# A change to a kernel

A Trainium2 kernel in raw Bass. Each change is traced through the code before it is run; then its result is given, and at the end why.

## The inputs

From the reference program:

~~~python
kernel_name = 'mk_prb_d1_jaxref_r4_1e84d6'
_drawn_inputs = setup_inputs
def setup_inputs(seed: int=0):
    np.random.seed(seed)
    _w = jnp.asarray
    def _L0_attn_setup():
        import jax, jax.numpy as jnp
        import numpy as np
        N_HEADS = 16
        HEAD_DIM = 64
        ROPE_THETA = 10000.0
        EPS = 1e-06
        def _rmsnorm(x, w):
            rms = jnp.sqrt(jnp.mean(jnp.square(x), axis=-1, keepdims=True) + EPS)
            return x / rms * w
        def _rope(x, cos, sin):
            x1, x2 = jnp.split(x, 2, axis=-1)
            return jnp.concatenate([x1 * cos - x2 * sin, x1 * sin + x2 * cos], axis=-1)
        key = jax.random.key(seed)
        ks = jax.random.split(key, 3)
        B, T, C = (2, 512, 256)
        x = jax.random.normal(ks[0], (B, T, C), dtype=jnp.float32)
        wqkv = jax.random.normal(ks[1], (3 * N_HEADS * HEAD_DIM, C), dtype=jnp.float32) * C ** (-0.5)
        wo = jax.random.normal(ks[2], (C, N_HEADS * HEAD_DIM), dtype=jnp.float32) * (N_HEADS * HEAD_DIM) ** (-0.5)
        q_norm_w = jnp.ones((HEAD_DIM,), dtype=jnp.float32)
        k_norm_w = jnp.ones((HEAD_DIM,), dtype=jnp.float32)
        return {'x': x, 'wqkv': wqkv, 'wo': wo, 'q_norm_w': q_norm_w, 'k_norm_w': k_norm_w}
    _L0_attn_in = _L0_attn_setup()
    def _L0_ffn_setup():
        import jax, jax.numpy as jnp
        import numpy as np
        B, S, H, E = (2, 2048, 256, 8)
        SCALE = 0.5
        key = jax.random.key(seed)
        k1, k2 = jax.random.split(key)
        x = jax.random.normal(k1, (B, S, H), dtype=jnp.float32)
        gate_w = jax.random.normal(k2, (E, H), dtype=jnp.float32) * 0.02
        coeff = SCALE * (1.0 + 0.05 * jnp.arange(E, dtype=jnp.float32))
        expert_w = coeff[:, None, None] * jnp.eye(H, dtype=jnp.float32)
        return {'x': x, 'gate_w': gate_w, 'expert_w': expert_w}
    _L0_ffn_in = _L0_ffn_setup()
    _d = {'L0_attn_x': _L0_attn_in['x'], 'L0_attn_wqkv': _L0_attn_in['wqkv'], 'L0_attn_wo': _L0_attn_in['wo'], 'L0_attn_q_norm_w': _L0_attn_in['q_norm_w'], 'L0_attn_k_norm_w': _L0_attn_in['k_norm_w'], 'L0_ffn_gate_w': _L0_ffn_in['gate_w'], 'L0_ffn_expert_w': _L0_ffn_in['expert_w']}
    _x0 = _d['L0_attn_x']
    _d['L0_attn_x'] = jax.random.normal(jax.random.fold_in(jax.random.key(seed), 1), (16, 512, 256), dtype=_x0.dtype)
    del _x0
    return _d
def setup_inputs(seed=0):
    import zlib
    import numpy as np
    out = dict(_drawn_inputs(seed))
    spreads = {'L0_attn_q_norm_w': (1.0, 0.6), 'L0_attn_k_norm_w': (1.0, 0.6)}
    factors = {}
    for name, (base, spread) in spreads.items():
        noise = np.random.default_rng([zlib.crc32(name.encode()), seed]).standard_normal(out[name].shape)
        drawn = base * np.exp(spread * noise) if base else spread * noise
        out[name] = jnp.asarray(drawn.astype(out[name].dtype))
    for name, factor in factors.items():
        out[name] = (out[name] * factor).astype(out[name].dtype)
    return out
~~~

## The kernel

This version passes the check below. Parts that the changes do not touch are left out, as marked.

~~~python
# ... lines 1 to 4 stand in the diff
from concourse.alu_op_type import AluOpType as ALU
ACT = mybir.ActivationFunctionType
AX = mybir.AxisListType
F32 = mybir.dt.float32
# ... lines 9 to 14 stand in the diff
HEADS_OF_PAIR = 2
PAIRS = HEADS // HEADS_OF_PAIR
SCALE = D ** -0.5
RMS_EPS = 1e-6
LN_EPS = 1e-5
# ... lines 20 to 30 stand in the diff
    def __call__(self, sem, by=1):
        self.n[sem] = self.n.get(sem, 0) + by
        return self.n[sem]
def block_program(nc, x, wqkv_t, wo_t, norm_w, rope_cos, rope_sin, expert_t, out):
    B, T, C = x.shape
    NT = T // P
    NC = C // P
# ... lines 38 to 44 stand in the diff
        def sb(name, shape, dt=F32):
            return ctx.enter_context(nc.sbuf_tensor(name, shape, dt))
# ... lines 47 to 53 stand in the diff
        nw = sb("nw", [P, 2, D])
# ... lines 55 to 67 stand in the diff
        ln_rstd = sb("ln_rstd", [P, NT])
# ... lines 69 to 75 stand in the diff
        qk_rot = sb("qk_rot", [P, NT, 2 * PW])
# ... lines 77 to 87 left out
        row_inv = sb("row_inv", [P, NT, 2, D])
# ... lines 89 to 94 stand in the diff
        ps_o = ctx.enter_context(nc.psum_tensor("ps_o", [P, 512], F32))
        s_consts_dve = sem("s_consts_dve")
        s_iota_dve = sem("s_iota_dve")
        s_pool_self = sem("s_pool_self")
# ... lines 99 to 104 left out
        s_x_free = sem("s_x_free")
# ... lines 106 to 109 left out
        s_xt_hi = sem("s_xt_hi")
        s_xt_lo = sem("s_xt_lo")
# ... lines 112 to 115 left out
        s_products = sem("s_products")
# ... lines 117 to 125 left out
        s_prob_t = sem("s_prob_t")
# ... lines 127 to 129 left out
        s_o = sem("s_o")
# ... lines 131 to 143 stand in the diff
            return u % PAIRS
        def batch_of(u):
            return u // PAIRS
        def gate_cols(u):
            return E if pair_of(u) == 0 else 0
        def tile(t):
            return slice(t * P, (t + 1) * P)
        def width(k):
# ... lines 152 to 176 stand in the diff
            cols = PAIRS * 3 * PW // 2
# ... lines 178 to 187 stand in the diff
                             (t_sin[:, :, 0, :], rope_sin)):
                sp.dma_start(dst, src).then_inc(s_consts_dve, 16)
            for n, (dst, src) in enumerate(weight_chunks()):
                if n >= 2:
# ... lines 192 to 223 stand in the diff
            def rotate(u, t):
                cos, sin, rot = [y.rearrange("p (h two d) -> p h two d", two=2, d=D // 2)
                                 for y in (qk_cos[:, t % 2, :], qk_sin[:, t % 2, :], qk_rot[:, t, :])]
                pool.wait_ge(s_products, NT * u + t + 1)
# ... lines 228 to 230 left out
            def scale(u, ts):
                pool.wait_ge(s_sums, NT * u + ts[-1] + 1)
                pool.tensor_tensor(rms_inv[:, ts[0]:ts[-1] + 1, :], ss[:, ts[0]:ts[-1] + 1, :], neg_half[:, :, :],
                                   ALU.pow).then_inc(s_pool_self, 1)
                pool.wait_ge(s_pool_self, seen(s_pool_self))
                for t in ts:
# ... lines 237 to 242 stand in the diff
                        pool.wait_ge(s_qk_t, 2 * (u + 1))
                    rotate(u + 1, 0)
                    rotate(u + 1, 1)
                    scale(u + 1, (0, 1))
                    rotate(u + 1, 2)
                    rotate(u + 1, 3)
# ... lines 249 to 254 stand in the diff
        @block.scalar
        def _(act):
# ... lines 257 to 263 stand in the diff
                n = NT * u + t
# ... lines 265 to 268 left out
                if gate:
                    act.activation(scores_g[:, t, :], ps_g[qkv_bank(u, t)][:, 0:E], ACT.Copy).then_inc(s_gate, 1)
                act.activation(v[:, u % 3, t, :], ps[:, 2 * PW:3 * PW], ACT.Copy).then_inc(s_v, 1)
            def take_qk(u):
                for n, dst in enumerate((k_t, q_t)):
                    act.wait_ge(s_qk_t, 2 * u + n + 1)
                    act.activation(dst[:, 0, :], ps_g[qk_bank(u, n)][:, :], ACT.Copy).then_inc(s_qk_hi, 1)
            def softmax(u, k):
                i, w, n = ITEMS[k], width(k), NT * u + k
                act.wait_ge(s_max, n + 1)
                for h in range(HEADS_OF_PAIR):
                    r = act.activation(prob[:, n % 2, h, 0:w], ps_s[:, h, 0:w], ACT.Exp, bias=neg_max[:, i, h:h + 1],
                                       scale=1.0, accum_out=row_sum[:, u % 2, i, h:h + 1])
                    r.then_inc(s_prob, 1)
            def take_pt(u, k):
                i, w = ITEMS[k], width(k)
                act.wait_ge(s_pt, NT * u + k + 1)
                act.activation(prob_t[:, :, 0:i + 1, tile(i)], ps_p[:, :, 0:w].rearrange("p h (j q) -> p h j q", q=P),
                               ACT.Copy).then_inc(s_prob_t, 1)
            def take_inverse(u):
                act.wait_ge(s_inv_ps, u + 1)
                if u >= 1:
                    act.wait_ge(s_o_n, u)
                act.activation(inv_t[:, :], ps_g[g_bank(u + 1, "inv")][:, :], ACT.Copy).then_inc(s_inv_t, 1)
# ... lines 293 to 299 stand in the diff
                    softmax(u, 0)
                if live(u + 1):
# ... lines 302 to 304 left out
                if live(u):
                    softmax(u, 1)
# ... lines 307 to 326 stand in the diff
        @block.tensor
        def _(pe):
            until = [(), (), ()]
            def bank(i, *released):
                for sem, n in until[i]:
                    pe.wait_ge(sem, n)
                until[i] = released
                return ps_g[i]
            def product(ps, lhs, rhs, parts):
                for c in parts:
                    for a, b in TERMS:
                        r = pe.matmul(ps, lhs(a, c), rhs(b, c), start=(c == parts[0] and (a, b) == TERMS[0]),
                                      stop=(c == parts[-1] and (a, b) == TERMS[-1]))
                return r
            def transpose_xn(b):
                pe.wait_ge(s_xn_pe, b + 1)
# ... lines 343 to 349 stand in the diff
                at = E - gate + pair_of(u) * 3 * PW
# ... lines 351 to 369 stand in the diff
                r.then_inc(s_proj, 1)
            def transpose_qk(u):
                pe.wait_ge(s_scaled, u + 1)
                for n in range(2):
                    ps = bank(qk_bank(u, n), (s_qk_lo, 2 * u + n + 1))
                    for t in range(NT):
                        r = pe.transpose(ps[:, tile(t)], qk_rot[:, t, tile(1 - n)], ident[:, :])
                    r.then_inc(s_qk_t, 1)
            def scores(u, k):
# ... lines 379 to 383 left out
                for m, (a, b) in enumerate(TERMS):
                    for h in range(HEADS_OF_PAIR):
                        rows = slice(h * D, (h + 1) * D)
                        pe.matmul(ps_s[:, h, 0:w], q_t[rows, a, tile(i)], k_t[rows, b, 0:w],
                                  start=(m == 0), stop=(m == 2))
                for h in range(HEADS_OF_PAIR):
                    r = pe.matmul(ps_s[:, h, tile(i)], ident_b[:, :], mask_b[:, :], start=False, stop=True,
                                  skip_group_check=True)
                r.then_inc(s_scores, 1)
            def transpose_probs(u, k):
                n = NT * u + k
                pe.wait_ge(s_prob, 2 * (n + 1))
                if n >= 1:
                    pe.wait_ge(s_prob_t, n)
                for h in range(HEADS_OF_PAIR):
# ... lines 399 to 414 stand in the diff
                for i in range(NT):
                    r = pe.transpose(ps[:, tile(i)], row_inv[:, i, :, :].rearrange("p h d -> p (h d)"),
# ... lines 417 to 422 stand in the diff
                    transpose_probs(u - 1, 3)
                if live(u + 1):
                    qkv(u + 1, 0)
                    qkv(u + 1, 1)
                    qkv(u + 1, 2)
# ... lines 428 to 456 stand in the diff
            for u in units:
                unit(u)
        @block.vector
        def _(dve):
            seen = Seen(dve)
            def own(r):
                r.then_inc(s_dve_self, 1)
                dve.wait_ge(s_dve_self, seen(s_dve_self))
            def row_stats(b):
# ... lines 466 to 470 left out
                for t in range(NT):
                    r = dve.bn_aggr(ln_mv[:, t, :], ln_stat[:, t, :])
                own(r)
# ... lines 474 to 492 stand in the diff
                    r = dve.max(top[:, t, :], scores_g[:, t, :])
                own(r)
                for t in range(NT):
# ... lines 496 to 504 stand in the diff
                if n >= 2:
                    dve.wait_ge(s_rot, n - 1)
                src = ps_g[qkv_bank(u, t)][:, gate:gate + 2 * PW].rearrange("p (n h d) -> p n h d", n=2, h=2)
# ... lines 508 to 510 left out
                r.then_inc(s_products, 1)
                dve.tensor_reduce(ss[:, t, :], qk_sq[:, t % 2, :, :], AX.X, ALU.add).then_inc(s_sums, 1)
            def take_qk(u):
                for n, dst in enumerate((k_t, q_t)):
                    dve.wait_ge(s_qk_hi, 2 * u + n + 1)
                    dve.tensor_tensor(dst[:, 1, :], ps_g[qk_bank(u, n)][:, :], dst[:, 0, :].bitcast(F32), ALU.subtract)\
                        .then_inc(s_qk_lo, 1)
            def row_max(u, k):
                i, w = ITEMS[k], width(k)
                dve.wait_ge(s_scores, NT * u + k + 1)
                dve.tensor_reduce(neg_max[:, i, :], ps_s[:, :, 0:w], AX.X, ALU.max, negate=True).then_inc(s_max, 1)
# ... lines 522 to 526 left out
            def normalise_o(u):
                dve.wait_ge(s_inv_t, u + 1)
                dve.wait_ge(s_o, u + 1)
                dve.tensor_tensor(o_n[:, :], ps_o[:, :], inv_t[:, :], ALU.mult).then_inc(s_o_n, 1)
            def take_o(u):
# ... lines 532 to 558 stand in the diff
                if live(u + 1):
# ... lines 560 to 562 left out
                if live(u):
# ... lines 564 to 575 stand in the diff
                    if pair_of(u) == STATS_PAIR:
# ... lines 577 to 592 stand in the diff
            own(dve.tensor_scalar(nw[:, 0, :], nw[:, 0, :], SCALE * D, None, ALU.mult))
            for table in (t_cos, t_sin):
                own(dve.tensor_copy(table[:, :, 1, :], table[:, :, 0, :]))
                for t in range(NT):
                    dve.tensor_tensor(table[:, t, :, :], table[:, t, :, :], nw[:, :, :], ALU.mult)
            for n, (dst, src) in enumerate(weight_chunks()):
                dve.wait_ge(w_loaded[n % 2], 16 * (n // 2 + 1))
                w = staged[:, (n % 2) * chunk:(n % 2) * chunk + src.free_size()]
                own(dve.tensor_copy(dst[:, 0, :], w))
# ... lines 602 to 607 stand in the diff
def rope_tables(T, half):
    f = np.float32
    expo = (np.arange(0, 2 * half, 2, dtype=f) / f(2 * half)).astype(np.float64)
    inv = (1.0 / (10000.0 ** expo).astype(f).astype(np.float64)).astype(f)
    ang = (np.arange(T, dtype=f)[:, None] * inv).astype(np.float64)
    return np.cos(ang).astype(f), np.sin(ang).astype(f)
def kernel(**inputs):
# ... lines 615 to 617 left out
    B, T, C = x.shape
# ... lines 619 to 621 left out
    wo_t = np.asarray(inputs["L0_attn_wo"]).reshape(C, PAIRS, 2 * D).transpose(2, 1, 0)
# ... lines 623 to 625 left out
    expert_t = np.asarray(inputs["L0_ffn_expert_w"]).reshape(-1, C, ncp, P).transpose(3, 2, 0, 1)
# ... lines 627 to 637 left out
    args = [nc.dram_tensor(k, a.shape, mybir.dt.from_np(a.dtype), kind="ExternalInput").ap() for k, a in arrays.items()]
    args.append(nc.dram_tensor("out", x.shape, F32, kind="ExternalOutput").ap())
# ... lines 640 to 642 left out
~~~

## The check

Each version is built for the chip and then run in the instruction-level simulator with its race detector on. The run must end, and the outputs must be finite and agree with the reference within bounds. A version can fail by a data race, a semaphore race, a deadlock, NaN or inf, wrong values, a read of memory that it has not written, or a refusal by the build. The simulator fills memory that was never written with NaN and refuses most reads of bytes that still belong to an earlier tile.

## Change 1, to the kernel above

~~~diff
--- before.py
+++ after.py
@@ -1,4 +1,5 @@
 from contextlib import ExitStack
+from functools import lru_cache
 import numpy as np
 import concourse.bass as bass
 from concourse import mybir
@@ -9,6 +10,7 @@
 F32R = mybir.dt.float32r
 BF16 = mybir.dt.bfloat16
 U32 = mybir.dt.uint32
+I32 = mybir.dt.int32
 P = 128
 HEADS = 16
 D = 64
@@ -20,11 +22,12 @@
 MASKED = -1e30
 TERMS = ((0, 0), (0, 1), (1, 0))
 ITEMS = (1, 3, 2, 0)
-USES = ("qkv0", "qkv1", "qkv2", "qkv3", "inv", "proj", "experts0", "xt0", "xt1", "kt", "qt", "experts1")
+GROUP = 2
 STATS_PAIR = 4
 NORM_PAIR = 5
 XT_PAIR = 6
 START_PAIR = 7
+CHOOSE_PAIR = 0
 class Seen:
     def __init__(self, eng):
         self.eng, self.n = eng, {}
@@ -38,7 +41,10 @@
     E = expert_t.shape[2]
     PW = 2 * D
     U = B * PAIRS
-    assert PW == P and E == PAIRS and C == 2 * P and T == 512
+    G = B // GROUP
+    GT = GROUP * NT
+    NS = GT + E - 1
+    assert PW == P and E == PAIRS and C == 2 * P and T == 512 and B % GROUP == 0 and GROUP == 2
     x_rows = x.rearrange("b (t p) c -> b p t c", p=P)
     out_rows = out.rearrange("b (t p) c -> b p t c", p=P)
     with ExitStack() as ctx:
@@ -47,7 +53,6 @@
         def sem(name):
             return ctx.enter_context(nc.semaphore(name))
         w_qkv = sb("w_qkv", [P, 2, NC, E + PAIRS * 3 * PW], F32R)
-        w_exp = sb("w_exp", [P, 2, NC, E, C], F32R)
         w_out = sb("w_out", [P, 2, PAIRS, C], F32R)
         t_cos = sb("t_cos", [P, NT, 2, D])
         t_sin = sb("t_sin", [P, NT, 2, D])
@@ -55,13 +60,17 @@
         ident = sb("ident", [P, P])
         ident_b = sb("ident_b", [P, P], BF16)
         mask_b = sb("mask_b", [P, P], BF16)
-        expert_no = sb("expert_no", [P, E])
-        expert_no_i = sb("expert_no_i", [P, E], mybir.dt.int32)
+        counts_i = sb("counts_i", [P, NS], I32)
+        tile_no = sb("tile_no", [P, NS])
+        thresholds = sb("thresholds", [P, GT])
+        tri_b = sb("tri_b", [P, P], BF16)
+        ones_b = sb("ones_b", [P, P], BF16)
+        before = sb("before", [P, E, E])
         neg_half = sb("neg_half", [P, 2, 4])
         xin = sb("xin", [P, NT, C])
-        xn = sb("xn", [P, NT, C])
-        acc = sb("acc", [P, 2, NT, C])
-        xn_t = sb("xn_t", [P, 2, 2, NC, T], F32R)
+        xn = sb("xn", [P, GROUP, NT, C])
+        acc = sb("acc", [P, 4, NT, C])
+        xn_t = sb("xn_t", [P, 2, NC, T], F32R)
         ln_stat = sb("ln_stat", [P, NT, 6])
         ln_mv = sb("ln_mv", [P, NT, 2])
         ln_ve = sb("ln_ve", [P, NT])
@@ -69,7 +78,25 @@
         top = sb("top", [P, NT, 8])
         top_i = sb("top_i", [P, NT, 8], U32)
         chosen = sb("chosen", [P, NT])
-        onehot = sb("onehot", [P, NT, E])
+        onehot = sb("onehot", [P, GT, E])
+        onehot_b = sb("onehot_b", [P, (GT + 1) * E], BF16)
+        rank = sb("rank", [P, GT + 1, E])
+        filled = sb("filled", [P, E, GT])
+        tiles_of_e = sb("tiles_of_e", [P, E])
+        earlier = sb("earlier", [P, E, E])
+        first_tile = sb("first_tile", [P, E])
+        end_tile = sb("end_tile", [P, E])
+        passed = sb("passed", [P, NS, E])
+        tile_expert = sb("tile_expert", [P, NS])
+        tile_expert_i = sb("tile_expert_i", [P, 2, NS], I32)
+        slot_of_e = sb("slot_of_e", [P, GT, E])
+        slot = sb("slot", [P, GT])
+        slot_i = sb("slot_i", [P, 2, GT], U32)
+        w_tile = sb("w_tile", [P, 2, 2, NC, C], F32R)
+        x_rows_s = sb("x_rows_s", [P, 2, C])
+        x_cols_s = sb("x_cols_s", [P, 2, 2, NC, P], F32R)
+        y_rows_s = sb("y_rows_s", [P, 2, C])
+        y_back = sb("y_back", [P, NT, C])
         scores_g = sb("scores_g", [P, NT, E])
         qk_cos = sb("qk_cos", [P, 2, 2 * PW])
         qk_sin = sb("qk_sin", [P, 2, 2 * PW])
@@ -89,6 +116,9 @@
         inv_t = sb("inv_t", [P, T])
         o_n = sb("o_n", [P, T])
         o_t = sb("o_t", [P, 2, 4, T], F32R)
+        w_dram = nc.dram_tensor("w_dram", [E, P, 2, NC, C], F32).ap()
+        x_dram = [nc.dram_tensor(f"x_dram{n}", [NS * P, C], F32).ap() for n in range(2)]
+        y_dram = [nc.dram_tensor(f"y_dram{n}", [NS * P, C], F32).ap() for n in range(2)]
         ps_g = [ctx.enter_context(nc.psum_tensor(f"ps_g{i}", [P, 512], F32)) for i in range(3)]
         ps_s = ctx.enter_context(nc.psum_tensor("ps_s", [P, 2, 512], F32))
         ps_p = ctx.enter_context(nc.psum_tensor("ps_p", [P, 2, 512], F32))
@@ -131,13 +161,33 @@
         s_o_n = sem("s_o_n")
         s_o_hi = sem("s_o_hi")
         s_o_lo = sem("s_o_lo")
+        s_onehot = sem("s_onehot")
+        s_rank = sem("s_rank")
+        s_rank_taken = sem("s_rank_taken")
+        s_slots = sem("s_slots")
+        s_x_zero = sem("s_x_zero")
+        s_zeroed = sem("s_zeroed")
+        s_scattered = sem("s_scattered")
+        s_xs_loaded = [sem(f"s_xs_loaded{i}") for i in range(2)]
+        s_w_tile = [sem(f"s_w_tile{i}") for i in range(2)]
+        s_we_loaded = [sem(f"s_we_loaded{i}") for i in range(2)]
+        s_we_split = sem("s_we_split")
+        s_we_stored = [sem(f"s_we_stored{i}") for i in range(2)]
+        s_wo_loaded = sem("s_wo_loaded")
+        s_wo_split = sem("s_wo_split")
+        s_xs_t = sem("s_xs_t")
+        s_xs_hi = sem("s_xs_hi")
+        s_xs_lo = sem("s_xs_lo")
         s_expert = sem("s_expert")
-        s_expert_added = sem("s_expert_added")
+        s_ys = sem("s_ys")
+        s_y_stored = [sem(f"s_y_stored{i}") for i in range(2)]
+        s_y_back = sem("s_y_back")
+        s_y_added = sem("s_y_added")
         s_proj = sem("s_proj")
         s_proj_added = sem("s_proj_added")
-        s_out_stored = sem("s_out_stored")
+        s_out_stored = [sem(f"s_out_stored{i}") for i in range(2)]
         block = ctx.enter_context(nc.Block())
-        units = range(-1, U + 3)
+        units = range(-1, U + 4)
         def live(u):
             return 0 <= u < U
         def pair_of(u):
@@ -152,25 +202,67 @@
             return (ITEMS[k] + 1) * P
         def turns_x(u):
             return pair_of(u) == XT_PAIR and 0 <= batch_of(u) and batch_of(u) + 1 < B
+        def ranks_in(u):
+            return batch_of(u) // GROUP if live(u) and u % (GROUP * PAIRS) == PAIRS else None
+        def slots_in(u):
+            return ranks_in(u - 1)
+        @lru_cache(None)
+        def sorted_tiles(u):
+            found = []
+            for g in range(G):
+                for s in range(NS):
+                    if u == (U - 5 + s // 3 if g == G - 1 else g * GROUP * PAIRS + 11 + s):
+                        found.append(g * NS + s)
+            return tuple(found)
+        def back_in(u):
+            for b in range(B):
+                g, half = divmod(b, GROUP)
+                if u == (U + half if g == G - 1 else g * GROUP * PAIRS + 27 + half):
+                    return b
+            return None
+        def added_in(u):
+            if u == U + 3:
+                return B - 1
+            b = back_in(u - 1)
+            return None if b == B - 1 else b
+        def projection(u):
+            if not 3 <= u < U + 3:
+                return None
+            return divmod(u - 3, 2)
+        @lru_cache(None)
+        def uses(u):
+            found = []
+            if live(u + 1):
+                found += ["qkv0", "qkv1", "qkv2", "qkv3"]
+            tiles = sorted_tiles(u)
+            found += [f"xs{i}" for i in tiles[0:2]]
+            if live(u - 1):
+                found += ["inv"]
+            found += [f"ex{i}" for i in tiles[0:1]] + [f"xs{i}" for i in tiles[2:3]] + [f"ex{i}" for i in tiles[1:3]]
+            if live(u + 1):
+                found += ["kt", "qt"]
+            if turns_x(u):
+                found += ["xt0", "xt1"]
+            if ranks_in(u) is not None:
+                found += ["rank"]
+            if projection(u):
+                found += ["proj"]
+            return tuple(found)
+        @lru_cache(None)
+        def uses_until(u):
+            return NC if u < 0 else uses_until(u - 1) + len(uses(u - 1))
         def g_bank(u, use):
-            at = 0
-            for n in range(-1, u):
-                at += len(USES) if turns_x(n) else len(USES) - 2
-            uses = USES if turns_x(u) else [n for n in USES if n not in ("xt0", "xt1")]
-            return (at + uses.index(use)) % 3
+            return (uses_until(u) + uses(u).index(use)) % 3
         def qkv_bank(u, t):
             return g_bank(u - 1, f"qkv{t}")
         def qk_bank(u, n):
             return g_bank(u - 1, ("kt", "qt")[n])
         def xt_bank(b, c):
             return g_bank((b - 1) * PAIRS + XT_PAIR, f"xt{c}") if b else c
-        def expert_bank(u, t):
-            return g_bank(u, f"experts{t // 2}")
-        def projection(u):
-            if not 3 <= u < U + 3:
-                return None
-            group, half = divmod(u - 3, 2)
-            return group, half, g_bank(u, "proj")
+        def tile_unit(i):
+            return next(u for u in units if i in sorted_tiles(u))
+        def loads(i):
+            return 16 * (i // 2 + 1)
         chunk = 2 * P * NT * 2
         staged = prob_t[:, :, :, :].rearrange("p a t n -> p (a t n)")
         def weight_chunks():
@@ -178,10 +270,8 @@
             for c in range(NC):
                 for at, n in ((0, E + cols), (E + cols, cols)):
                     yield w_qkv[:, :, c, at:at + n], wqkv_t[:, c, at:at + n]
-            for c in range(NC):
-                yield (w_exp[:, :, c, :, :].rearrange("p a e n -> p a (e n)"),
-                       expert_t[:, c, :, :].rearrange("p e n -> p (e n)"))
-            yield (w_out[:, :, :, :].rearrange("p a h n -> p a (h n)"), wo_t.rearrange("p h n -> p (h n)"))
+        wo_raw = acc[:, 2:4, :, :].rearrange("p a t (n c) -> p (a t n) c", c=C)
+        we_raw = y_back[:, :, :].rearrange("p (n k) c -> p n k c", n=2)
         @block.sync
         def _(sp):
             for dst, src in ((xin[:, :, :], x_rows[0]), (nw[:, :, :], norm_w), (t_cos[:, :, 0, :], rope_cos),
@@ -192,32 +282,81 @@
                     sp.wait_ge(s_w_free, n - 1)
                 at = (n % 2) * chunk
                 sp.dma_start(staged[:, at:at + src.free_size()], src).then_inc(w_loaded[n % 2], 16)
-            for b in range(B + 1):
-                if 0 < b:
-                    for half in range(2):
-                        rows = slice(2 * half, 2 * half + 2)
-                        sp.wait_ge(s_proj_added, PAIRS * (b - 1) + PAIRS - 1 + half)
-                        sp.dma_start(out_rows[b - 1][:, rows, :], acc[:, (b - 1) % 2, rows, :]).then_inc(s_out_stored, 16)
-                if b + 1 < B:
+            sp.dma_start(wo_raw, wo_t).then_inc(s_wo_loaded, 16)
+            sp.wait_ge(s_x_zero, 1)
+            for n in range(2):
+                sp.dma_start(x_dram[n].rearrange("(s p) c -> p s c", p=P),
+                             xn[:, 1, 0:1, :].to_broadcast([P, NS, C])).then_inc(s_zeroed, 16)
+            for e in range(2):
+                sp.dma_start(we_raw[:, e, :, :], expert_t[:, :, e, :]).then_inc(s_we_loaded[e], 16)
+            def fetch(i):
+                g, s = divmod(i, NS)
+                if i >= 2:
+                    sp.wait_ge(s_xs_t, i - 1)
+                    sp.wait_ge(s_expert, i - 1)
+                sp.wait_ge(s_scattered, 16 * GT * (g + 1))
+                sp.dma_start(x_rows_s[:, i % 2, :], x_dram[g % 2][s * P:(s + 1) * P, :]).then_inc(s_xs_loaded[i % 2], 16)
+                sp.wait_ge(s_slots, g + 1)
+                for n in range(2):
+                    sp.wait_ge(s_we_stored[n], 16 * E // 2)
+                e = sp.value_load(tile_expert_i[0:1, g % 2, s:s + 1], min_val=0, max_val=E - 1)
+                sp.dma_start(w_tile[:, i % 2, :, :, :].rearrange("p a c n -> p (a c n)").bitcast(F32),
+                             w_dram[bass.ds(e, 1), :, :, :, :].rearrange("e p a c n -> p (e a c n)"))\
+                    .then_inc(s_w_tile[i % 2], 16)
+            def store(i):
+                g, s = divmod(i, NS)
+                sp.wait_ge(s_ys, i + 1)
+                sp.dma_start(y_dram[g % 2][s * P:(s + 1) * P, :], y_rows_s[:, i % 2, :]).then_inc(s_y_stored[i % 2], 16)
+            def unit(u):
+                if 0 <= u < E:
+                    sp.wait_ge(s_we_split, u + 1)
+                    sp.dma_start(w_dram[u], w_tile[:, u % 2, :, :, :].bitcast(F32)).then_inc(s_we_stored[u % 2], 16)
+                    if u + 2 < E:
+                        sp.dma_start(we_raw[:, u % 2, :, :], expert_t[:, :, u + 2, :]).then_inc(s_we_loaded[u % 2], 16)
+                b = batch_of(u) + 1
+                if pair_of(u) == START_PAIR and b + 1 < B:
                     sp.wait_ge(s_x_free, b + 1)
                     sp.dma_start(xin[:, :, :], x_rows[b + 1]).then_inc(s_x_loaded, 16)
-            sp.wait_ge(s_out_stored, 16 * 2 * B)
+                if u == E:
+                    fetch(0)
+                    fetch(1)
+                for i in sorted_tiles(u):
+                    store(i)
+                    if i + 2 < G * NS:
+                        fetch(i + 2)
+                b = added_in(u)
+                if b is not None:
+                    sp.wait_ge(s_y_added, b + 1)
+                    sp.dma_start(out_rows[b], acc[:, b % 4, :, :]).then_inc(s_out_stored[b % 2], 16)
+            for u in units:
+                unit(u)
+            for n in range(2):
+                sp.wait_ge(s_out_stored[n], 16 * B // 2)
         @block.gpsimd
         def _(pool):
             seen = Seen(pool)
             pool.memset(ident[:, :], 0.0)
             pool.memset(ident_b[:, :], 0.0)
             pool.memset(mask_b[:, :], 0.0)
+            pool.memset(tri_b[:, :], 0.0)
+            pool.memset(ones_b[:, :], 1.0)
+            pool.memset(before[:, :, :], 0.0)
+            pool.memset(onehot_b[:, GT * E:], 0.0)
+            pool.memset(xn[:, 1, 0, :], 0.0).then_inc(s_x_zero, 1)
             pool.memset(neg_half[:, :, :], -0.5)
             pool.memset(qk_sq[:, :, :, D:D + 1], D * RMS_EPS)
-            pool.iota(expert_no_i[:, :], [[1, E]], base=0, channel_multiplier=0).then_inc(s_pool_self, 1)
+            pool.iota(counts_i[:, :], [[1, NS]], base=0, channel_multiplier=0).then_inc(s_pool_self, 1)
             pool.wait_ge(s_pool_self, seen(s_pool_self))
             for m in (ident, ident_b):
                 pool.affine_select(out=m[:, :], in_=m[:, :], compare_op=ALU.not_equal, fill=1.0,
                                    base=0, pattern=[[-1, P]], channel_multiplier=1)
             pool.affine_select(out=mask_b[:, :], in_=mask_b[:, :], compare_op=ALU.is_ge, fill=MASKED,
+                               base=0, pattern=[[-1, P]], channel_multiplier=1)
+            pool.affine_select(out=tri_b[:, :], in_=tri_b[:, :], compare_op=ALU.is_ge, fill=1.0,
                                base=0, pattern=[[-1, P]], channel_multiplier=1).then_inc(s_masks_pe, 1)
-            pool.tensor_copy(expert_no[:, :], expert_no_i[:, :]).then_inc(s_iota_dve, 1)
+            pool.affine_select(out=before[:, :, :], in_=before[:, :, :], compare_op=ALU.is_ge, fill=1.0,
+                               base=0, pattern=[[-1, E], [1, E]], channel_multiplier=0)
+            pool.tensor_copy(tile_no[:, :], counts_i[:, :]).then_inc(s_iota_dve, 1)
             def row_deviations(b):
                 pool.wait_ge(s_var_pool, b + 1)
                 pool.tensor_tensor(ln_rstd[:, :], ln_ve[:, :], neg_half[:, 0, :], ALU.pow).then_inc(s_rstd_dve, 1)
@@ -237,6 +376,23 @@
                     rot = qk_rot[:, t, :].rearrange("p (n d) -> p n d", d=D)
                     r = pool.tensor_tensor(rot, rot, rms_inv[:, t, :].unsqueeze(2).to_broadcast([P, 4, D]), ALU.mult)
                 return r
+            def scatter_rows(g):
+                pool.wait_ge(s_slots, g + 1)
+                if g == 0:
+                    pool.wait_ge(s_zeroed, 32)
+                for t in range(GT):
+                    pool.indirect_dma_start(x_dram[g % 2], bass.IndirectOffsetOnAxis(ap=slot_i[:, g % 2, t:t + 1], axis=0),
+                                            xn[:, t // NT, t % NT, :], None).then_inc(s_scattered, 16)
+            def gather_rows(b):
+                g, half = divmod(b, GROUP)
+                for n in range(2):
+                    pool.wait_ge(s_y_stored[n], 16 * ((NS * (g + 1) + 1 - n) // 2))
+                if b >= 1:
+                    pool.wait_ge(s_y_added, b)
+                for t in range(NT):
+                    at = slot_i[:, g % 2, half * NT + t:half * NT + t + 1]
+                    pool.indirect_dma_start(y_back[:, t, :], None, y_dram[g % 2],
+                                            bass.IndirectOffsetOnAxis(ap=at, axis=0)).then_inc(s_y_back, 16)
             def unit(u):
                 if live(u + 1):
                     if u >= 0:
@@ -249,6 +405,10 @@
                     scale(u + 1, (2, 3)).then_inc(s_scaled, 1)
                 if live(u) and pair_of(u) == STATS_PAIR and batch_of(u) + 1 < B:
                     row_deviations(batch_of(u) + 1)
+                if slots_in(u) is not None:
+                    scatter_rows(slots_in(u))
+                if back_in(u) is not None:
+                    gather_rows(back_in(u))
             row_deviations(0)
             for u in units:
                 unit(u)
@@ -257,7 +417,7 @@
             def take_xt(b):
                 for c in range(NC):
                     act.wait_ge(s_xt, NC * b + c + 1)
-                    act.activation(xn_t[:, b % 2, 0, c, :], ps_g[xt_bank(b, c)][:, :], ACT.Copy).then_inc(s_xt_hi, 1)
+                    act.activation(xn_t[:, 0, c, :], ps_g[xt_bank(b, c)][:, :], ACT.Copy).then_inc(s_xt_hi, 1)
             def take_qkv(u, t):
                 gate = gate_cols(u)
                 ps = ps_g[qkv_bank(u, t)][:, gate:]
@@ -293,7 +453,17 @@
             def take_o(u):
                 act.wait_ge(s_o_n, u + 1)
                 act.activation(o_t[:, 0, u % 4, :], o_n[:, :], ACT.Copy).then_inc(s_o_hi, 1)
+            def take_xs(u, i):
+                act.wait_ge(s_xs_t, i + 1)
+                act.activation(x_cols_s[:, i % 2, 0, :, :].rearrange("p c t -> p (c t)"), ps_g[g_bank(u, f"xs{i}")][:, 0:C],
+                               ACT.Copy).then_inc(s_xs_hi, 1)
+            def take_ys(u, i):
+                act.wait_ge(s_expert, i + 1)
+                if i >= 2:
+                    act.wait_ge(s_y_stored[i % 2], loads(i - 2))
+                act.activation(y_rows_s[:, i % 2, :], ps_g[g_bank(u, f"ex{i}")][:, 0:C], ACT.Copy).then_inc(s_ys, 1)
             def unit(u):
+                tiles = sorted_tiles(u)
                 if live(u - 1):
                     take_pt(u - 1, 3)
                 if live(u):
@@ -307,20 +477,32 @@
                     take_pt(u, 0)
                 if live(u + 1):
                     take_qkv(u + 1, 3)
+                for i in tiles[0:2]:
+                    take_xs(u, i)
+                if live(u):
+                    softmax(u, 2)
                 if live(u - 1):
                     take_inverse(u - 1)
                 if live(u):
-                    softmax(u, 2)
                     take_pt(u, 1)
                 if live(u - 1):
                     take_o(u - 1)
+                for i in tiles[0:1]:
+                    take_ys(u, i)
+                for i in tiles[2:3]:
+                    take_xs(u, i)
+                for i in tiles[1:2]:
+                    take_ys(u, i)
                 if live(u):
                     softmax(u, 3)
-                    take_pt(u, 2)
+                for i in tiles[2:3]:
+                    take_ys(u, i)
+                if live(u + 1):
+                    take_qk(u + 1)
                 if turns_x(u):
                     take_xt(batch_of(u) + 1)
-                if live(u + 1):
-                    take_qk(u + 1)
+                if live(u):
+                    take_pt(u, 2)
             take_xt(0)
             for u in units:
                 unit(u)
@@ -343,7 +525,7 @@
                 for c in range(NC):
                     ps = bank(xt_bank(b, c), (s_xt_lo, NC * b + c + 1))
                     for t in range(NT):
-                        r = pe.transpose(ps[:, tile(t)], xn[:, t, tile(c)], ident[:, :])
+                        r = pe.transpose(ps[:, tile(t)], xn[:, b % GROUP, t, tile(c)], ident[:, :])
                     r.then_inc(s_xt, 1)
             def qkv(u, t):
                 b, gate = batch_of(u), gate_cols(u)
@@ -351,19 +533,33 @@
                 if pair_of(u) == 0 and t == 0:
                     pe.wait_ge(s_xt_lo, NC * (b + 1))
                 n = NT * u + t
-                product(bank(qkv_bank(u, t), (s_products, n + 1))[:, 0:gate + 3 * PW], lambda a, c: xn_t[:, b % 2, a, c, tile(t)],
+                product(bank(qkv_bank(u, t), (s_products, n + 1))[:, 0:gate + 3 * PW], lambda a, c: xn_t[:, a, c, tile(t)],
                         lambda w, c: w_qkv[:, w, c, at:at + gate + 3 * PW], range(NC)).then_inc(s_qkv, 1)
-            def experts(u, ts):
-                b = batch_of(u)
-                ps = bank(expert_bank(u, ts[0]), (s_expert_added, NT * u + ts[-1] + 1))
-                for t in ts:
-                    r = product(ps[:, (t % 2) * C:(t % 2 + 1) * C], lambda a, c: xn_t[:, b % 2, a, c, tile(t)],
-                                lambda w, c: w_exp[:, w, c, pair_of(u), :], range(NC))
-                r.then_inc(s_expert, 1)
+            def transpose_xs(u, i):
+                pe.wait_ge(s_xs_loaded[i % 2], loads(i))
+                ps = bank(g_bank(u, f"xs{i}"), (s_xs_lo, i + 1))
+                for c in range(NC):
+                    r = pe.transpose(ps[:, tile(c)], x_rows_s[:, i % 2, tile(c)], ident[:, :])
+                r.then_inc(s_xs_t, 1)
+            def expert(u, i):
+                pe.wait_ge(s_xs_lo, i + 1)
+                pe.wait_ge(s_w_tile[i % 2], loads(i))
+                product(bank(g_bank(u, f"ex{i}"), (s_ys, i + 1))[:, 0:C], lambda a, c: x_cols_s[:, i % 2, a, c, :],
+                        lambda w, c: w_tile[:, i % 2, w, c, :], range(NC)).then_inc(s_expert, 1)
+            def ranks(u):
+                g, n = ranks_in(u), (GT + 1) * E
+                pe.wait_ge(s_onehot, GROUP * (g + 1))
+                ps = bank(g_bank(u, "rank"), (s_rank_taken, g + 1))
+                pe.matmul(ps[:, 0:n], tri_b[:, :], onehot_b[:, :], start=True, stop=False, skip_group_check=True)
+                for back in range(1, GT + 1):
+                    r = pe.matmul(ps[:, back * E:n], ones_b[:, :], onehot_b[:, 0:n - back * E], start=False,
+                                  stop=(back == GT), skip_group_check=True)
+                r.then_inc(s_rank, 1)
             def project(u):
-                group, half, i = projection(u)
+                group, half = projection(u)
                 pe.wait_ge(s_o_lo, 2 * group + 2)
-                ps = bank(i, (s_proj_added, u - 2))
+                pe.wait_ge(s_wo_split, pair_of(2 * group) + 2)
+                ps = bank(g_bank(u, "proj"), (s_proj_added, u - 2))
                 for t in (2 * half, 2 * half + 1):
                     r = product(ps[:, (t % 2) * C:(t % 2 + 1) * C], lambda a, n: o_t[:, a, (2 * group + n) % 4, tile(t)],
                                 lambda w, n: w_out[:, w, pair_of(2 * group + n), :], range(2))
@@ -399,16 +595,18 @@
                     for j in range(ITEMS[k] + 1):
                         r = pe.transpose(ps_p[:, h, tile(j)], prob[:, n % 2, h, tile(j)], ident[:, :])
                 r.then_inc(s_pt, 1)
-            def values(u):
-                pe.wait_ge(s_prob_t, NT * (u + 1))
-                if u >= 1:
-                    pe.wait_ge(s_o_n, u)
-                for j in range(NT):
+            def values(u, js):
+                if js[0] == 0:
+                    pe.wait_ge(s_prob_t, NT * (u + 1))
+                    if u >= 1:
+                        pe.wait_ge(s_o_n, u)
+                for j in js:
                     for h in range(HEADS_OF_PAIR):
                         rows = slice(h * D, (h + 1) * D)
                         r = pe.matmul(ps_o[rows, j * P:], v[:, u % 3, j, rows], prob_t[:, h, j, j * P:],
                                       start=(j == 0), stop=(j == NT - 1), skip_group_check=True)
-                r.then_inc(s_o, 1)
+                if js[-1] == NT - 1:
+                    r.then_inc(s_o, 1)
             def transpose_inverse(u):
                 pe.wait_ge(s_inv, u + 1)
                 ps = bank(g_bank(u + 1, "inv"), (s_inv_t, u + 1))
@@ -417,6 +615,7 @@
                                      ident[:, :])
                 r.then_inc(s_inv_ps, 1)
             def unit(u):
+                tiles = sorted_tiles(u)
                 if live(u):
                     scores(u, 0)
                 if live(u - 1):
@@ -428,29 +627,38 @@
                 if live(u):
                     scores(u, 1)
                 if live(u - 1):
-                    values(u - 1)
+                    values(u - 1, (0, 1))
                 if live(u):
                     transpose_probs(u, 0)
                 if live(u + 1):
                     qkv(u + 1, 3)
-                if live(u - 1):
-                    transpose_inverse(u - 1)
+                for i in tiles[0:2]:
+                    transpose_xs(u, i)
                 if live(u):
                     scores(u, 2)
                     transpose_probs(u, 1)
+                if live(u - 1):
+                    values(u - 1, (2, 3))
+                    transpose_inverse(u - 1)
+                for i in tiles[0:1]:
+                    expert(u, i)
+                for i in tiles[2:3]:
+                    transpose_xs(u, i)
+                for i in tiles[1:2]:
+                    expert(u, i)
+                if live(u):
+                    scores(u, 3)
+                    transpose_probs(u, 2)
+                for i in tiles[2:3]:
+                    expert(u, i)
+                if live(u + 1):
+                    transpose_qk(u + 1)
+                if turns_x(u):
+                    transpose_xn(batch_of(u) + 1)
+                if ranks_in(u) is not None:
+                    ranks(u)
                 if projection(u):
                     project(u)
-                if live(u):
-                    experts(u, (0, 1))
-                if live(u):
-                    scores(u, 3)
-                    transpose_probs(u, 2)
-                if turns_x(u):
-                    transpose_xn(batch_of(u) + 1)
-                if live(u + 1):
-                    transpose_qk(u + 1)
-                if live(u):
-                    experts(u, (2, 3))
             pe.wait_ge(s_masks_pe, 1)
             transpose_xn(0)
             pe.wait_ge(s_weights_pe, 1)
@@ -474,19 +682,23 @@
                 dve.tensor_scalar(ln_ve[:, :], ln_mv[:, :, 1], LN_EPS, None, ALU.add).then_inc(s_var_pool, 1)
             def normalise_x(b):
                 dve.wait_ge(s_rstd_dve, b + 1)
+                if b == 1:
+                    dve.wait_ge(s_zeroed, 32)
+                if b >= GROUP:
+                    dve.wait_ge(s_scattered, 16 * GT * (b // GROUP))
                 for t in range(NT):
-                    r = dve.tensor_scalar(xn[:, t, :], xin[:, t, :], ln_mv[:, t, 0:1], ln_rstd[:, t:t + 1],
+                    r = dve.tensor_scalar(xn[:, b % GROUP, t, :], xin[:, t, :], ln_mv[:, t, 0:1], ln_rstd[:, t:t + 1],
                                           ALU.subtract, ALU.mult)
                 r.then_inc(s_xn_pe, 1)
             def take_xt(b):
                 for c in range(NC):
                     dve.wait_ge(s_xt_hi, NC * b + c + 1)
-                    dve.tensor_tensor(xn_t[:, b % 2, 1, c, :], ps_g[xt_bank(b, c)][:, :],
-                                      xn_t[:, b % 2, 0, c, :].bitcast(F32), ALU.subtract).then_inc(s_xt_lo, 1)
+                    dve.tensor_tensor(xn_t[:, 1, c, :], ps_g[xt_bank(b, c)][:, :],
+                                      xn_t[:, 0, c, :].bitcast(F32), ALU.subtract).then_inc(s_xt_lo, 1)
             def start_rows(b):
-                if b >= 2:
-                    dve.wait_ge(s_out_stored, 16 * 2 * (b - 1))
-                dve.tensor_tensor(acc[:, b % 2, :, :], xin[:, :, :], xn[:, :, :], ALU.add).then_inc(s_x_free, 1)
+                if b >= 4:
+                    dve.wait_ge(s_out_stored[b % 2], loads(b - 4))
+                dve.tensor_tensor(acc[:, b % 4, :, :], xin[:, :, :], xn[:, b % GROUP, :, :], ALU.add).then_inc(s_x_free, 1)
             def choose(b):
                 dve.wait_ge(s_gate, NT * (b + 1))
                 for t in range(NT):
@@ -496,9 +708,57 @@
                     r = dve.max_index(top_i[:, t, :], top[:, t, :], scores_g[:, t, :])
                 own(r)
                 own(dve.tensor_copy(chosen[:, :], top_i[:, :, 0]))
+                at = b % GROUP * NT
                 for t in range(NT):
-                    r = dve.tensor_scalar(onehot[:, t, :], expert_no[:, :], chosen[:, t:t + 1], None, ALU.is_equal)
+                    r = dve.tensor_scalar(onehot[:, at + t, :], tile_no[:, 0:E], chosen[:, t:t + 1], None, ALU.is_equal)
                 own(r)
+                dve.tensor_copy(onehot_b[:, at * E:(at + NT) * E], onehot[:, at:at + NT, :].rearrange("p t e -> p (t e)"))\
+                    .then_inc(s_onehot, 1)
+            def take_rank(u):
+                g = ranks_in(u)
+                dve.wait_ge(s_rank, g + 1)
+                dve.tensor_copy(rank[:, :, :].rearrange("p t e -> p (t e)"), ps_g[g_bank(u, "rank")][:, 0:(GT + 1) * E])\
+                    .then_inc(s_rank_taken, 1)
+            def find_slots(g):
+                dve.wait_ge(s_rank_taken, g + 1)
+                own(dve.tensor_tensor(filled[:, :, :], rank[:, GT, :].unsqueeze(2).to_broadcast([P, E, GT]),
+                                      thresholds[:, :].unsqueeze(1).to_broadcast([P, E, GT]), ALU.is_gt))
+                own(dve.tensor_reduce(tiles_of_e[:, :], filled[:, :, :], AX.X, ALU.add))
+                own(dve.tensor_tensor(earlier[:, :, :], before[:, :, :], tiles_of_e[:, :].unsqueeze(1).to_broadcast([P, E, E]),
+                                      ALU.mult))
+                own(dve.tensor_reduce(first_tile[:, :], earlier[:, :, :], AX.X, ALU.add))
+                own(dve.tensor_tensor(end_tile[:, :], first_tile[:, :], tiles_of_e[:, :], ALU.add))
+                own(dve.tensor_tensor(passed[:, :, :], tile_no[:, :].unsqueeze(2).to_broadcast([P, NS, E]),
+                                      end_tile[:, :].unsqueeze(1).to_broadcast([P, NS, E]), ALU.is_ge))
+                own(dve.tensor_reduce(tile_expert[:, :], passed[:, :, :], AX.X, ALU.add))
+                own(dve.tensor_scalar(tile_expert[:, :], tile_expert[:, :], float(E - 1), None, ALU.min))
+                dve.tensor_copy(tile_expert_i[:, g % 2, :], tile_expert[:, :])
+                own(dve.scalar_tensor_tensor(slot_of_e[:, :, :], first_tile[:, :].unsqueeze(1).to_broadcast([P, GT, E]),
+                                             float(P), rank[:, 0:GT, :], ALU.mult, ALU.add))
+                own(dve.tensor_tensor(slot_of_e[:, :, :], slot_of_e[:, :, :], onehot[:, :, :], ALU.mult))
+                own(dve.tensor_reduce(slot[:, :], slot_of_e[:, :, :], AX.X, ALU.add))
+                dve.tensor_copy(slot_i[:, g % 2, :], slot[:, :]).then_inc(s_slots, 1)
+            def take_xs(u, i):
+                dve.wait_ge(s_xs_hi, i + 1)
+                dve.tensor_tensor(x_cols_s[:, i % 2, 1, :, :].rearrange("p c t -> p (c t)"),
+                                  ps_g[g_bank(u, f"xs{i}")][:, 0:C],
+                                  x_cols_s[:, i % 2, 0, :, :].rearrange("p c t -> p (c t)").bitcast(F32), ALU.subtract)\
+                    .then_inc(s_xs_lo, 1)
+            def add_experts(b):
+                dve.wait_ge(s_y_back, 16 * NT * (b + 1))
+                dve.wait_ge(s_proj_added, PAIRS * (b + 1))
+                dve.tensor_tensor(acc[:, b % 4, :, :], acc[:, b % 4, :, :], y_back[:, :, :], ALU.add).then_inc(s_y_added, 1)
+            def split_weights(n):
+                dve.wait_ge(s_wo_loaded, 16)
+                own(dve.tensor_copy(w_out[:, 0, n, :], wo_raw[:, n, :]))
+                dve.tensor_tensor(w_out[:, 1, n, :], wo_raw[:, n, :], w_out[:, 0, n, :].bitcast(F32), ALU.subtract)\
+                    .then_inc(s_wo_split, 1)
+                dve.wait_ge(s_we_loaded[n % 2], loads(n))
+                if n >= 2:
+                    dve.wait_ge(s_we_stored[n % 2], loads(n - 2))
+                own(dve.tensor_copy(w_tile[:, n % 2, 0, :, :], we_raw[:, n % 2, :, :]))
+                dve.tensor_tensor(w_tile[:, n % 2, 1, :, :], we_raw[:, n % 2, :, :], w_tile[:, n % 2, 0, :, :].bitcast(F32),
+                                  ALU.subtract).then_inc(s_we_split, 1)
             def rope_products(u, t):
                 n, gate = NT * u + t, gate_cols(u)
                 dve.wait_ge(s_v, n + 1)
@@ -532,27 +792,20 @@
                 dve.wait_ge(s_o_hi, u + 1)
                 dve.tensor_tensor(o_t[:, 1, u % 4, :], o_n[:, :], o_t[:, 0, u % 4, :].bitcast(F32), ALU.subtract)\
                     .then_inc(s_o_lo, 1)
-            def take_experts(u, ts):
-                b = batch_of(u)
-                dve.wait_ge(s_expert, 2 * u + ts[0] // 2 + 1)
-                if projection(u):
-                    dve.wait_ge(s_proj_added, u - 2)
-                for t in ts:
-                    dve.scalar_tensor_tensor(acc[:, b % 2, t, :], ps_g[expert_bank(u, t)][:, (t % 2) * C:(t % 2 + 1) * C],
-                                             onehot[:, t, pair_of(u):pair_of(u) + 1], acc[:, b % 2, t, :],
-                                             ALU.mult, ALU.add).then_inc(s_expert_added, 1)
             def take_projection(u):
-                group, half, i = projection(u)
-                b = batch_of(2 * group)
+                group, half = projection(u)
+                b, i = batch_of(2 * group), g_bank(u, "proj")
                 rows = slice(2 * half, 2 * half + 2)
                 dve.wait_ge(s_proj, u - 2)
-                dve.tensor_tensor(acc[:, b % 2, rows, :], ps_g[i][:, :].rearrange("p (t c) -> p t c", c=C),
-                                  acc[:, b % 2, rows, :], ALU.add).then_inc(s_proj_added, 1)
+                dve.tensor_tensor(acc[:, b % 4, rows, :], ps_g[i][:, :].rearrange("p (t c) -> p t c", c=C),
+                                  acc[:, b % 4, rows, :], ALU.add).then_inc(s_proj_added, 1)
             def unit(u):
+                tiles = sorted_tiles(u)
                 if live(u):
                     row_max(u, 0)
+                if projection(u - 1):
+                    take_projection(u - 1)
                 if live(u - 1):
-                    take_experts(u - 1, (2, 3))
                     invert_sums(u - 1)
                 if pair_of(u) == START_PAIR and batch_of(u) + 1 < B:
                     start_rows(batch_of(u) + 1)
@@ -564,12 +817,12 @@
                     row_max(u, 1)
                 if live(u + 1):
                     rope_products(u + 1, 3)
+                for i in tiles[0:2]:
+                    take_xs(u, i)
                 if live(u):
                     row_max(u, 2)
-                    if pair_of(u) == 0:
+                    if pair_of(u) == CHOOSE_PAIR:
                         choose(batch_of(u))
-                if projection(u):
-                    take_projection(u)
                 if live(u - 1):
                     normalise_o(u - 1)
                 if live(u) and batch_of(u) + 1 < B:
@@ -577,16 +830,24 @@
                         row_stats(batch_of(u) + 1)
                     if pair_of(u) == NORM_PAIR:
                         normalise_x(batch_of(u) + 1)
-                if live(u):
-                    take_experts(u, (0, 1))
+                if slots_in(u) is not None:
+                    find_slots(slots_in(u))
+                for i in tiles[2:3]:
+                    take_xs(u, i)
                 if live(u):
                     row_max(u, 3)
+                if live(u + 1):
+                    take_qk(u + 1)
+                if turns_x(u):
+                    take_xt(batch_of(u) + 1)
+                if ranks_in(u) is not None:
+                    take_rank(u)
                 if live(u - 1):
                     take_o(u - 1)
-                if turns_x(u):
-                    take_xt(batch_of(u) + 1)
-                if live(u + 1):
-                    take_qk(u + 1)
+                if 0 <= u < E:
+                    split_weights(u)
+                if added_in(u) is not None:
+                    add_experts(added_in(u))
             dve.wait_ge(s_consts_dve, 64)
             row_stats(0)
             normalise_x(0)
@@ -602,6 +863,7 @@
                 dve.tensor_tensor(dst[:, 1, :], w, dst[:, 0, :].bitcast(F32), ALU.subtract).then_inc(s_w_free, 1)
             dve.drain().then_inc(s_weights_pe, 1)
             dve.wait_ge(s_iota_dve, 1)
+            dve.tensor_scalar(thresholds[:, :], tile_no[:, 0:GT], float(P), None, ALU.mult)
             take_xt(0)
             for u in units:
                 unit(u)
~~~

### Trace

1. Diff order.
- Constants: USES goes; GROUP=2, CHOOSE_PAIR, I32 and G, GT=8, NS=15 come.
- SBUF: w_exp and expert_no go. xn holds two batches, acc four, xn_t one. Routing tables, w_tile, x_rows_s, x_cols_s, y_rows_s and y_back are new. DRAM gains w_dram, x_dram[2], y_dram[2].
- Semaphores for these; s_out_stored splits by parity; units run to U+3.
- Schedule helpers: sorted_tiles, back_in, added_in, uses, g_bank.
- SP: wo load, zero fill, expert store, fetch, store, output.
- Pool: constants, scatter, gather.
- ACT: take_xs, take_ys, new order.
- PE: transpose_xs, expert, ranks, split values, new order.
- DVE: find_slots, split_weights, add_experts, deferred take_projection.

2. Space. Removed per partition: w_exp 32768, half of xn_t 8192. Added: xn 4096, acc 8192, w_tile 8192, x_rows_s 2048, x_cols_s 4096, y_rows_s 2048, y_back 4096, and about 3 KiB of small tables. The total shrinks.

3. Bank order. `uses` gives qkv0-3, xs of the first two tiles, inv, ex0, xs2, ex1, ex2, kt, qt, xt, rank, proj. PE calls come in exactly that order. The start count NC=2 matches xt_bank(0,c)=c. With three tiles, ex1 reuses inv's bank (s_inv_t) and ex2 reuses ex0's (s_ys); ACT performs take_inverse and take_ys of tile 0 before what depends on them. Proj's bank comes back at qkv2 of the next unit; `take_projection(u - 1)` stands right after row_max(u,0), whose scores PE issues first. No cycle there.

4. Split values. Could take_pt(u,1), item 3, which writes prob_t j 0..3, overtake values(u-1,(2,3))? Its s_pt increment comes from transpose_probs(u,1), ahead of those matmuls, so that wait alone does not protect them. ACT runs `take_inverse(u - 1)` first, waiting on s_inv_ps, which transpose_inverse raises after values (2,3); the Trainium skill's TensorE page says matmuls complete in program order. take_pt(u,0), item 1, writes only j 0,1, already read by then. At u=0 no values run. ps_o keeps its bits, as no other group uses that bank.

5. xn_t single. Is batch b still being read when take_xt(b+1) writes? At pair 6, PE has issued qkv(u+1,3) of pair 7 before transpose_xn; s_xt follows it. The next batch's qkv waits `s_xt_lo, NC * (b + 1)`.

6. xn. Pool zeroes xn[:,1,0] and raises s_x_zero; SP reads it; normalise_x(1) waits s_zeroed 32. normalise_x(2) at u=13 waits scattered 128; scatter 0 runs at u=9. b=3 also needs 128, correct. The last group scatters at u=121.

7. Ranks. tri_b is 1 where p<q, so the matmul gives the exclusive prefix; the eight ones_b matmuls add earlier tiles. Block 8 holds zeros, so it becomes the totals. `before[a,b]` is 1 for b<a, so first_tile is the exclusive sum. Tiles total at most 8+7=15=NS; slots lie below 1920. tile_expert is capped at 7. One-hots and counts are exact. onehot_b's tail and tri_b precede s_masks_pe on Pool; tile_no and before precede s_iota_dve.

8. Expert weights. DVE splits n=0..7 at u=0..7 into w_tile[n%2]; n>=2 waits s_we_stored loads(n-2). SP stores after s_we_split, then reloads we_raw, whose reads are over. fetch waits both stored semaphores at 64, four stores each. wo_raw lives in acc[2:4]; start_rows(2) comes at u=15, after the last split at u=7. project at u=9 needs s_wo_split 8, raised at u=7.

9. SP cycle test. At u=8 SP waits for scatter 0, in Pool unit 9; x_rows[2] was already issued at u=7. At u=24, after store(13), fetch(15) waits scattered 256 from Pool unit 25. Tile 14 at u=25 was fetched at u=23, and take_ys(14) needs only store(12). DVE 25 reaches find_slots. For the last group fetch(105) waits at u=120 likewise. In units 123..127, xs2 needs fetch(i+2), after store(i), after take_ys of tile 0; ACT reaches that before take_xs of tile 2, and PE has issued ex0 first. Closed.

10. Buffers. fetch(i) waits s_xs_t and s_expert at i-1, so tile i-2 has been used. x_cols_s: xs2 comes after ex0 on PE. y_rows_s: take_ys waits the store of i-2. That wait also keeps two stores off one parity semaphore at once. s_xs_loaded and s_w_tile are held the same way by s_xs_t and s_expert.

11. DRAM reuse. x_dram[0] is scattered again at u=41; group 0's last fetch was consumed by u=25 and DVE passed it before s_slots. y_dram[0] is stored again at u=43, after s_y_added 2. slot_i and tile_expert_i are double-buffered on the same spacing. Padding rows hold zeros or old finite rows and are never gathered.

12. Gather and output. Group 0 waits 8 and 7 stores; group 7 waits 60 and 60. Gather 1 at u=28 waits s_y_added 1, raised at DVE's u=28, whose Pool needs precede the gather. start_rows(4) at u=31 waits parity 0 at 16, stored at u=28. b=12 and b=14 may be in flight together on one semaphore, but only the final wait for 128 follows. At u=131 the last take_projection precedes add_experts(15), which waits 128.

13. Tail: acc rows of half 1 are written by take_projection at units 129 and 131 with no DVE semaphore between. The earlier tail did the same at units 128 and 130 on the in-order queue and passed the detector; two DVE operations intervene here.

14. Legality. w_tile loads go through bitcast(F32), so HWDGE does not cast. Indirect DMAs go from Pool. PSUM is read only by ACT and DVE. Open points: the eight scatters of a group are mutually unordered and write distinct rows, harmless if addresses are resolved; and 120 `value_load` calls on SP need registers.

15. No fault followed through. The riskiest access is take_pt(u,1) against values(u-1,(2,3)), closed by take_inverse's s_inv_ps wait. What remains is builder treatment of registers and detector treatment of scatters. The forecast is a pass.

Verdict before the run: it passes the check (chance of passing: 75 in 100).

### Result

The version failed with a data race.

~~~text
RaceCondition: Single-core race (core 0)
READ(acc) without proper synchronization with prior op WRITE(acc) which is DVE instruction #3720, but this READ is only synchronized with DVE instructions through #3719.
Prior Instruction I-38741 : DVE TensorTensor wait:S[s_proj]>=126 out=[dt.float32@acc_set+3584:[[4096, 128], [1, 512]]] in=[dt.float32@ps_g2_set:[[512, 128], [1, 512]], dt.float32@acc_set+3584:[[4096, 128], [1, 512]]] op=AluOpType.add  update:S[s_proj_added]++1
Current Instruction I-38748 : DVE TensorTensor wait:S[s_proj]>=128 out=[dt.float32@acc_set+3584:[[4096, 128], [1, 512]]] in=[dt.float32@ps_g1_set:[[512, 128], [1, 512]], dt.float32@acc_set+3584:[[4096, 128], [1, 512]]] op=AluOpType.add  update:S[s_proj_added]++1
~~~

## Trying a fix

Step 13 saw this pair but cleared it wrongly. Both instructions are take_projection on batch 15, rows 2 and 3 (3 * 1024 + 512 = 3584): the write waits s_proj 126, the read 128. In the old tail, take_projection(128) preceded normalise_o(127) in unit 128. ACT's take_o waited s_o_n and raised s_o_hi, for which DVE's take_o waited, so the first write was confirmed before unit 130. `take_projection(u - 1)` moves the pair to units 129 and 131, after the last normalise_o. Two intervening DVE operations confirm nothing. The repair must make DVE wait for its earlier projection addition. In take_projection, s_proj_added has reached u - 3; waiting for that whole count covers every projection and leaves no earlier increment uncounted.

~~~diff
--- before.py
+++ after.py
@@ -797,4 +797,5 @@
                 b, i = batch_of(2 * group), g_bank(u, "proj")
                 rows = slice(2 * half, 2 * half + 2)
+                dve.wait_ge(s_proj_added, u - 3)
                 dve.wait_ge(s_proj, u - 2)
                 dve.tensor_tensor(acc[:, b % 4, rows, :], ps_g[i][:, :].rearrange("p (t c) -> p t c", c=C),
~~~

The first projection waits for 0, the last for 127, and every counted increment was issued earlier on DVE, so the wait cannot close a cycle. It confirms the 126th addition before the read. Later increments are ordered behind the wait. After the reported read only add_experts(15), which already waits 128, and its output store remain. A fault hidden in that tail is the main risk; a pass is likely. Chance of passing: 88 in 100.

The patched version passed the check.

The run confirms that the pair is now ordered and that no wait hangs; the patched version was not run on a chip. The patch cures the fault but orders more than it needs: `u - 4` is the count that ends with the earlier write, while `u - 3` also waits for the previous unit's addition, which touches other rows. Through unit 129 the round through ACT's `take_o` has already ordered the previous unit's addition, so the wait adds order only in units 130 and 131. No other printed place shows the slip.

## Why change 1 failed

The rule behind the message: a later read on the same engine needs a semaphore path from the earlier write or an explicit drain between them, and queue order is neither.

On a chip, `add_experts(14)` and `take_projection(129)` run between; the Trainium skill's VectorE page reports that one intervening DVE op removed the stale read. Likely only the checker objects; not run.

The trace in hindsight. Step 13 went wrong. It reached the right pair, "units 129 and 131 with no DVE semaphore between", then closed it with "The earlier tail did the same at units 128 and 130" and with two intervening operations. The tails were not the same. Reading `pe.wait_ge(s_o_lo, 2 * group + 2)` for `project(130)` gives 128, reached in unit 128, before the write in unit 129, so that wait could not carry it. Intervening operations bear on the chip, not on a checker that asks for a semaphore path or an explicit drain. Step 15's "No fault followed through" and its forecast rest on that step and fall with it.

Step 3 noted that proj's bank returns at qkv2 of the next unit, which holds only where that next unit still has `qkv` uses, so up to the `proj` of unit 125. Units 128 to 130 were not run by hand there: no later use takes the bank of unit 128's `proj`, and `proj` of unit 130 takes that of `inv`.

To carry over. When a change reorders the work around a write and a later read of the same bytes on one engine, find which increment between them used to carry the write's completion back to that engine, and whether it still stands between them. Recheck that path in the drain units, where bank reuse and other work no longer supply it.
